# A change to a kernel

A Trainium2 kernel in raw Bass. Each change is traced through the code before it is run; then its result is given, and at the end why.

## The inputs

The reference program's inputs, by name, type and shape:

~~~text
x: float32 [50000, 64]
src: int32 [25000]
dst: int32 [25000]
edge_attr_64: float32 [25000, 64]
L0_gnn_u: float32 [16, 16]
L0_gnn_W1: float32 [144, 256]
L0_gnn_b1: float32 [256]
L0_gnn_W2: float32 [256, 64]
L0_gnn_b2: float32 [64]
L1_gnn_W1: float32 [64, 64]
L1_gnn_a_src1: float32 [64]
L1_gnn_a_dst1: float32 [64]
L1_gnn_b1: float32 [64]
L1_gnn_W2: float32 [64, 64]
L1_gnn_a_src2: float32 [64]
L1_gnn_a_dst2: float32 [64]
L1_gnn_b2: float32 [64]
~~~

## The kernel

This version passes the check below. Parts that the changes do not touch are left out, as marked.

~~~python
from contextlib import ExitStack
import concourse.bass as bass
from concourse import mybir
from concourse.alu_op_type import AluOpType as ALU
F32 = mybir.dt.float32
BF16 = mybir.dt.bfloat16
I32 = mybir.dt.int32
ACT = mybir.ActivationFunctionType
AX = mybir.AxisListType
P = 128
BIG = 1.0e30
EPS = 1e-5
SLOPE = 0.2
N = 50000
E = 25000
D = 64
HID = 256
ROW = D + 2
J = 8
CH = P * J
CHUNKS = -(-N // CH)
LAST = N - CH
SHIFT = (CHUNKS - 1) * CH - LAST
EC = -(-E // P)
EPARTS = 4
EW = EC // EPARTS
FULLP = E // EC
RESTC = E - FULLP * EC
# ... lines 29 to 35 stand in the diff
EARLY_ZEROS = 6
SETUP_ZEROS = 14
AGG_ROWS = -(-(PADROW + 1) // (P * ZERO_DMAS)) * P * ZERO_DMAS
ZERO_ROWS = AGG_ROWS // (P * ZERO_DMAS)
SKIP = 1 << 16
def wait(eng, sem, value):
    if isinstance(value, int) and value <= 0:
        return
    eng.wait_ge(sem, value)
def steps(eng, count, lead, unroll, body, tail, ahead=0):
    trips = (count - 1 - ahead) // unroll
    for t in range(lead):
        body(t, t)
    with eng.Fori(lead // unroll, trips) as r:
        for b in range(unroll):
            body(r * unroll + b, b)
    for t in range(trips * unroll, count + tail):
        body(t, t)
def chunk_base(t):
    return min(t * CH, LAST) if isinstance(t, int) else t * CH
def flat(dram, start, rows, width):
    f = dram.rearrange("n c -> (n c)")
    return f[bass.ds(start * width, P * rows * width)].rearrange("(p f) -> p f", p=P)
class Mem:
    def __init__(self, nc, ctx, tag):
        self.nc, self.ctx, self.tag = nc, ctx, tag
        self.sems = []
    def sb(self, name, shape, dt=F32):
        return self.ctx.enter_context(self.nc.sbuf_tensor(f"{name}_{self.tag}", shape, dt))
    def ps(self, name, shape):
        return self.ctx.enter_context(self.nc.psum_tensor(f"{name}_{self.tag}", shape, F32))
    def sem(self, name):
        self.sems.append(self.ctx.enter_context(self.nc.semaphore(f"{name}_{self.tag}")))
        return self.sems[-1]
    def block(self):
        numbers = sorted(s.num for s in self.sems)
        def clear():
            start = numbers[0]
            for a, b in zip(numbers, numbers[1:] + [None]):
                if b != a + 1:
                    self.nc.gpsimd.sem_clear(range(start, a + 1))
# ... lines 77 to 82 stand in the diff
        QP = P // EPARTS
        key_i = tmp.sb("key_i", [P, EC + 1], I32)
        src_i = tmp.sb("src_i", [P, EC], I32)
        key = tmp.sb("key", [P, EC + 1])
        falls = tmp.sb("falls", [P, EC])
        anyfall = tmp.sb("anyfall", [P, 1])
        ones = tmp.sb("ones", [P, P])
        half = tmp.sb("half", [P, P])
        flag = tmp.sb("flag", [1, 1], I32)
        row_i = tmp.sb("row_i", [P, QP * EC], I32)
        row = tmp.sb("row", [P, QP * EC])
        junk = tmp.sb("junk", [P, QP * EC])
        seen = tmp.sb("seen", [P, EC])
        count = tmp.sb("count", [P, EPARTS + 1, EC])
        place = tmp.sb("place", [P, EC])
        place_i = tmp.sb("place_i", [P, EC], I32)
        ps_f = tmp.ps("ps_f", [P, 512])
        sem = tmp.sem
        filled, keys_in, srcs_in, copied = sem("filled"), sem("keys_in"), sem("srcs_in"), sem("copied")
        half_set, keyed, falls_found, falls_summed, flag_set = (sem(n) for n in (
            "half_set", "keyed", "falls_found", "falls_summed", "flag_set"))
        row_filled, row_in, row_ready, counted, tied, placed = (sem(n) for n in (
            "row_filled", "row_in", "row_ready", "counted", "tied", "placed"))
        zero_ready = sem("zero_ready")
        ctx.enter_context(nc.allow_non_contiguous_dma(reason="one key of each partition"))
        block = tmp.block()
        @block.sync
        def _(sp):
            sp.wait_ge(filled, 1)
            sp.dma_start(key_i[0:FULLP, 0:EC], W["dst"][0:FULLP * EC].rearrange("(p c) -> p c", c=EC)).then_inc(keys_in, 16)
            sp.dma_start(key_i[FULLP:FULLP + 1, 0:RESTC],
                         W["dst"][FULLP * EC:E].rearrange("(p c) -> p c", p=1)).then_inc(keys_in, 16)
            sp.dma_start(key_i[0:FULLP - 1, EC:EC + 1],
                         W["dst"][EC:FULLP * EC].rearrange("(p c) -> p c", c=EC)[:, 0:1]).then_inc(keys_in, 16)
            sp.dma_start(key_i[FULLP - 1:FULLP, EC:EC + 1],
                         W["dst"][FULLP * EC:FULLP * EC + 1].rearrange("(p c) -> p c", p=1)).then_inc(keys_in, 16)
            for name in ("dst", "src"):
                sp.dma_start(W[f"{name}_ordered"][0:FULLP * EC].rearrange("(p c) -> p c", c=EC),
                             W[name][0:FULLP * EC].rearrange("(p c) -> p c", c=EC)).then_inc(copied, 16)
                sp.dma_start(W[f"{name}_ordered"][FULLP * EC:E].rearrange("(p c) -> p c", p=1),
                             W[name][FULLP * EC:E].rearrange("(p c) -> p c", p=1)).then_inc(copied, 16)
            sp.wait_ge(copied, 16 * 4)
            sp.wait_ge(flag_set, 1)
            unordered = sp.value_load(flag[0:1, 0:1], min_val=0, max_val=P)
            with sp.If(unordered > 0):
                sp.dma_start(src_i[0:FULLP, :], W["src"][0:FULLP * EC].rearrange("(p c) -> p c", c=EC)).then_inc(srcs_in, 16)
                sp.dma_start(src_i[FULLP:FULLP + 1, 0:RESTC],
                             W["src"][FULLP * EC:E].rearrange("(p c) -> p c", p=1)).then_inc(srcs_in, 16)
                for part in range(EPARTS):
                    wait(sp, row_ready, 2 * part)
                    first, n = part * QP * EC, QP * EC
                    if part == EPARTS - 1:
                        sp.wait_ge(row_filled, 1)
                        n = E - first
                    sp.dma_start(row_i[:, 0:n], W["dst"][first:first + n].partition_broadcast(P)).then_inc(row_in, 16)
        @block.scalar
        def _(act):
# ... lines 140 to 147 stand in the diff
            pe.wait_ge(falls_found, 2)
            nc.tensor.matmul(ps_f[:, 0:1], ones[:], anyfall[:], start=True, stop=True).then_inc(falls_summed, 1)
        @block.vector
        def _(dve):
            dve.wait_ge(keys_in, 16 * 4)
            nc.vector.tensor_copy(key[:], key_i[:]).then_inc(keyed, 1)
            dve.wait_ge(keyed, 1)
            nc.vector.tensor_tensor(falls[:], key[:, 0:EC], key[:, 1:EC + 1], ALU.is_gt).then_inc(falls_found, 1)
            dve.wait_ge(falls_found, 1)
            nc.vector.tensor_reduce(anyfall[:], falls[:], AX.X, ALU.max).then_inc(falls_found, 1)
            dve.wait_ge(falls_summed, 1)
            nc.vector.tensor_copy(flag[:], ps_f[0:1, 0:1]).then_inc(flag_set, 1)
            dve.wait_ge(flag_set, 1)
            unordered = dve.value_load(flag[0:1, 0:1], min_val=0, max_val=P)
            with dve.If(unordered > 0):
                dve.wait_ge(half_set, 1)
                dve.wait_ge(filled, 3)
                for part in range(EPARTS):
                    dve.wait_ge(row_in, 16 * part + 16)
                    wait(dve, counted, EC * part)
                    nc.vector.tensor_copy(row[:], row_i[:]).then_inc(row_ready, 1)
                    dve.wait_ge(row_ready, 2 * part + 1)
                    view = row[:].rearrange("p (q c) -> p q c", c=EC)
                    nc.vector.tensor_tensor(view, view, half[:, part * QP:part * QP + QP].unsqueeze(2).to_broadcast([P, QP, EC]),
                                            ALU.subtract).then_inc(row_ready, 1)
                    dve.wait_ge(row_ready, 2 * part + 2)
                    if part == EPARTS - 2:
                        nc.vector.memset(row_i[:], N).then_inc(row_filled, 1)
                    def lower(c):
                        nc.vector.scalar_tensor_tensor(
                            out=junk[:], in0=row[:], scalar=key[:, bass.ds(c, 1)], in1=ones[:, 0:1].to_broadcast([P, QP * EC]),
                            op0=ALU.is_lt, op1=ALU.mult, accum_out=count[:, part, bass.ds(c, 1)]).then_inc(counted, 1)
                    wait(dve, counted, EC * part)
                    lower(0)
                    with dve.Fori(1, EC) as c:
# ... lines 183 to 201 left out
        def _(pool):
            nc.gpsimd.memset(key_i[:], N).then_inc(filled, 1)
            nc.gpsimd.memset(src_i[:], 0).then_inc(filled, 1)
            nc.gpsimd.memset(ones[:], 1.0).then_inc(filled, 1)
            nc.gpsimd.memset(half[:], 0.5).then_inc(filled, 1)
            nc.gpsimd.memset(con["zero"][:], 0.0).then_inc(zero_ready, 1)
            pool.wait_ge(filled, 4)
            nc.gpsimd.affine_select(out=half[:], in_=half[:], compare_op=ALU.is_gt, fill=0.0, base=0,
                                    pattern=[[-1, P]], channel_multiplier=1).then_inc(half_set, 1)
            pool.wait_ge(flag_set, 1)
            unordered = pool.value_load(flag[0:1, 0:1], min_val=0, max_val=P)
            with pool.If(unordered > 0):
                pool.wait_ge(copied, 16 * 4)
                pool.wait_ge(srcs_in, 16 * 2)
                pool.wait_ge(placed, 2)
                for name, tile in (("dst", key_i), ("src", src_i)):
                    for c in range(EC):
                        nc.gpsimd.indirect_dma_start(
                            out=W[f"{name}_ordered"].rearrange("(n o) -> n o", o=1),
                            out_offset=bass.IndirectOffsetOnAxis(ap=place_i[:, c:c + 1], axis=0),
                            in_=tile[:, c:c + 1], in_offset=None, bounds_check=E - 1,
                            oob_is_err=False).then_inc(con["reordered"], 16)
                pool.wait_ge(con["reordered"], 16 * 2 * EC)
def setup(nc, mem, con, W):
    with ExitStack() as ctx:
        tmp = Mem(nc, ctx, "setup")
        io392 = tmp.sb("io392", [P, J * CHUNKS], I32)
        dumi = tmp.sb("dumi", [P, GROUPS, GT], I32)
        piota = tmp.sb("piota", [P, 1], I32)
        ones = tmp.sb("ones", [P, P])
        srcc = tmp.sb("srcc", [P, GROUPS * GT], I32)
        di = tmp.sb("di", [P, EC + 2], I32)
        q = tmp.sb("q", [P, 12, EC])
        qi = tmp.sb("qi", [P, 6, EC], I32)
        nend = tmp.sb("nend", [P, 4])
# ... lines 237 to 244 stand in the diff
        def _(pool):
            nc.gpsimd.memset(ones[:], 1.0).then_inc(filled, 1)
            nc.gpsimd.memset(con["bd1"][:], 0.0).then_inc(filled, 1)
            nc.gpsimd.memset(con["bd2"][:], 0.0).then_inc(filled, 1)
            nc.gpsimd.memset(di[:], N).then_inc(filled, 1)
            nc.gpsimd.memset(con["srcg"][:], 0).then_inc(filled, 1)
            nc.gpsimd.memset(srcc[:], PADROW).then_inc(filled, 1)
            nc.gpsimd.iota(io392[:], pattern=[[1, J * CHUNKS]], base=0, channel_multiplier=0).then_inc(filled, 1)
            nc.gpsimd.iota(dumi[:], pattern=[[0, GROUPS], [P, GT]], base=N, channel_multiplier=1).then_inc(filled, 1)
            nc.gpsimd.iota(piota[:], pattern=[[0, 1]], base=0, channel_multiplier=1).then_inc(filled, 1)
            pool.wait_ge(filled, 9)
            nc.gpsimd.affine_select(out=con["ident"][:], in_=ones[:], compare_op=ALU.is_equal, fill=0.0, base=0,
                                    pattern=[[1, P]], channel_multiplier=-1).then_inc(pooled, 1)
            nc.gpsimd.affine_select(out=con["later"][:], in_=ones[:], compare_op=ALU.is_gt, fill=0.0, base=0,
                                    pattern=[[1, P]], channel_multiplier=-1).then_inc(pooled, 1)
            nc.gpsimd.affine_select(out=con["earlier"][:], in_=ones[:], compare_op=ALU.is_gt, fill=0.0, base=0,
                                    pattern=[[-1, P]], channel_multiplier=1).then_inc(pooled, 1)
            nc.gpsimd.tensor_copy(con["iota"][:], io392[:]).then_inc(pooled, 1)
            nc.gpsimd.tensor_copy(con["dummy"][:], dumi[:].rearrange("p g i -> p (g i)")).then_inc(pooled, 1)
            nc.gpsimd.tensor_copy(con["pidx"][:], piota[:]).then_inc(pooled, 1)
            nc.gpsimd.memset(con["nzrows"][:], 0.0).then_inc(pooled, 1)
            pool.wait_ge(pooled, 7)
            nc.gpsimd.memset(con["nzrows"][:, :, ROW - 1:ROW], -BIG).then_inc(pooled, 1)
        @block.sync
        def _(sp):
            sp.wait_ge(filled, 6)
            main = (GROUPS - 1) * GE
            src_g = W["src"][0:main].rearrange("(g p i) -> p g i", p=P, i=GT)
            sp.dma_start(srcc[:, 0:(GROUPS - 1) * GT].rearrange("p (g i) -> p g i", i=GT), src_g).then_inc(edge_loaded, 16)
            sp.dma_start(srcc[0:LASTE // GT, (GROUPS - 1) * GT:],
                         W["src"][main:E].rearrange("(p i) -> p i", i=GT)).then_inc(edge_loaded, 16)
            sp.dma_start(di[0:FULLP, 1:EC + 1], W["dst_ordered"][0:FULLP * EC].rearrange("(p c) -> p c", c=EC)).then_inc(edge_loaded, 16)
            sp.dma_start(di[FULLP:FULLP + 1, 1:RESTC + 1],
                         W["dst_ordered"][FULLP * EC:E].rearrange("(p c) -> p c", p=1)).then_inc(edge_loaded, 16)
            sp.dma_start(di[1:FULLP + 1, 0:1], W["dst_ordered"][0:FULLP * EC].rearrange("(p c) -> p c", c=EC)[:, EC - 1:EC]).then_inc(edge_loaded, 16)
            sp.dma_start(di[0:FULLP - 1, EC + 1:EC + 2],
                         W["dst_ordered"][EC:FULLP * EC].rearrange("(p c) -> p c", c=EC)[:, 0:1]).then_inc(edge_loaded, 16)
            sp.dma_start(di[FULLP - 1:FULLP, EC + 1:EC + 2],
                         W["dst_ordered"][FULLP * EC:FULLP * EC + 1].rearrange("(p c) -> p c", p=1)).then_inc(edge_loaded, 16)
            sp.dma_start(con["srcg"][0:FULLP, :], W["src_ordered"][0:FULLP * EC].rearrange("(p c) -> p c", c=EC)).then_inc(edge_loaded, 16)
            sp.dma_start(con["srcg"][FULLP:FULLP + 1, 0:RESTC],
                         W["src_ordered"][FULLP * EC:E].rearrange("(p c) -> p c", p=1)).then_inc(edge_loaded, 16)
        @block.scalar
# ... lines 288 to 294 stand in the diff
            pe.wait_ge(dve_step, 1)
            nc.tensor.matmul(ps_f[:, 0:P], q[:, 0, EC - 1:EC].to_broadcast([P, P]), con["ident"][:],
                             start=True, stop=True).then_inc(ends_spread, 1)
        @block.vector
        def _(dve):
            count = [0]
            def link(ins):
                count[0] += 1
                ins.then_inc(dve_step, 1)
                dve.wait_ge(dve_step, count[0])
            dve.wait_ge(edge_loaded, 16 * 9)
            dve.wait_ge(pooled, 8)
            d = di[:, 1:EC + 1]
            key, prv, nxt, t0, t1, same, endf, lead, t2 = (q[:, k, :] for k in range(9))
            link(nc.vector.tensor_copy(key, d))
            link(nc.vector.tensor_copy(con["lastkey"][:], key[:, EC - 1:EC]))
            link(nc.vector.tensor_copy(prv, di[:, 0:EC]))
            link(nc.vector.tensor_copy(nxt, di[:, 2:EC + 2]))
            link(nc.vector.tensor_tensor(same, key, prv, ALU.is_equal))
            link(nc.vector.tensor_tensor(endf, key, nxt, ALU.not_equal))
            link(nc.vector.memset(t0, 1.0))
            link(nc.vector.memset(t0[:, 0:1], 0.0))
            link(nc.vector.tensor_tensor(con["same"][:], same, t0, ALU.mult))
            link(nc.vector.tensor_scalar(con["cut"][:], con["same"][:], BIG, -BIG, ALU.mult, ALU.add))
            link(nc.vector.tensor_tensor(t1[:, 0:1], prv[:, 0:1], con["pidx"][:], ALU.add))
            link(nc.vector.tensor_scalar(t1[:, 1:2], con["pidx"][:], 0.5, None, ALU.is_ge))
            link(nc.vector.tensor_scalar(lead, key, prv[:, 0:1], t1[:, 1:2], ALU.is_equal, ALU.mult))
            link(nc.vector.tensor_tensor(con["leadend"][:], lead, endf, ALU.mult))
            link(nc.vector.tensor_tensor(t2, endf, con["leadend"][:], ALU.subtract))
            link(nc.vector.tensor_scalar(t0, t2, -float(SKIP), float(SKIP), ALU.mult, ALU.add))
            link(nc.vector.tensor_tensor(con["rowidx"][:], t0, key, ALU.add))
            link(nc.vector.tensor_reduce(nend[:, 0:1], con["leadend"][:], AX.X, ALU.add))
            link(nc.vector.tensor_scalar(nend[:, 1:2], nend[:, 0:1], -float(SKIP), float(SKIP), ALU.mult, ALU.add))
            link(nc.vector.tensor_tensor(con["leadidx"][:], nend[:, 1:2], key[:, 0:1], ALU.add))
            link(nc.vector.tensor_scalar(t0, key, float((CHUNKS - 1) * CH), float(SHIFT), ALU.is_ge, ALU.mult))
# ... lines 330 to 339 left out
            dve.wait_ge(ends_spread, 1)
# ... lines 341 to 345 left out
def sum_edges(nc, con, W):
    with ExitStack() as ctx:
        tmp = Mem(nc, ctx, "agg")
# ... lines 349 to 361 left out
        sem = tmp.sem
        keys_in, attr_in = [sem("keys_in0"), sem("keys_in1")], [sem("attr_in0"), sem("attr_in1")]
# ... lines 364 to 382 left out
                 (con["b2row"][:], W["b2"].partition_broadcast(P)), (con["gb2row"][:], W["gb2"].partition_broadcast(P))]
        for l in range(2):
            w, bd = W[f"gW{l + 1}"], con[f"bd{l + 1}"]
            for h in range(2):
                loads += [(wst[D * h:D * h + D, l, :], w), (bd[D * h:D * h + D, ROW * h:ROW * h + D], w)]
            loads += [(av[:, l, 0:1], W[f"as{l + 1}"].rearrange("(n o) -> n o", o=1)),
                      (av[:, l, 1:2], W[f"ad{l + 1}"].rearrange("(n o) -> n o", o=1))]
        loads += [(con["gb1col"][D * h:D * h + D, :], W["gb1"].rearrange("(n o) -> n o", o=1)) for h in range(2)]
        ctx.enter_context(nc.allow_non_contiguous_dma(reason="vectors as columns"))
        block = tmp.block()
        attr = W["ea"].rearrange("n c -> (n c)")
        def groups(eng, body):
            steps(eng, GROUPS, ALONE, 2, body, 0)
        def landed(g, b):
            return 16 * (g // 2 + 1) if isinstance(g, int) else 8 * (g - b) + 16
        def adds(g, b):
            return 16 * GT * (g // 2 + 1) if isinstance(g, int) else 8 * GT * (g - b) + 16 * GT
        @block.sync
        def _(sp):
            def body(g, b):
                b %= 2
                wait(sp, eq_built, GT * (g - 1))
                if not isinstance(g, int) or g < GROUPS - 1:
                    sp.dma_start(krow[:, b], W["src"][bass.ds(g * GE, GE)].partition_broadcast(P)).then_inc(keys_in[b], 16)
                else:
                    wait(sp, padded, 2)
                    sp.dma_start(krow[:, b, 0:LASTE], W["src"][E - LASTE:E].partition_broadcast(P)).then_inc(keys_in[b], 16)
                wait(sp, part0_out, g - 1)
                wait(sp, rest1_out, g - 1)
                if not isinstance(g, int) or g < GROUPS - 1:
                    sp.dma_start(ea[:, b].rearrange("p i c -> p (i c)"),
                                 attr[bass.ds(g * GE * D, GE * D)].rearrange("(p f) -> p f", p=P)).then_inc(attr_in[b], 16)
                else:
                    sp.dma_start(ea[0:LASTE // GT, b].rearrange("p i c -> p (i c)"),
                                 attr[(E - LASTE) * D:E * D].rearrange("(p f) -> p f", f=GT * D)).then_inc(attr_in[b], 16)
# ... lines 418 to 423 stand in the diff
            nc.vector.memset(onec[:], 1.0).then_inc(ones_set, 1)
            def indices(g, b):
                dve.wait_ge(counted, g + 1)
                wait(dve, idx_out, g - 1)
                nc.vector.scalar_tensor_tensor(out=away[:, b], in0=ps_d[b][:, 0:GT], scalar=0.5,
                                               in1=con["dumdiff"][:, bass.ds(g * GT, GT)], op0=ALU.is_ge,
                                               op1=ALU.mult).then_inc(away_out, 1)
                dve.wait_ge(away_out, g + 1)
                wait(dve, added[b], adds(g, b) - 16 * GT)
                nc.vector.tensor_tensor(idx[:, b], away[:, b], con["srckey"][:, bass.ds(g * GT, GT)],
                                        ALU.add).then_inc(idx_out, 1)
            def body(g, b):
                b %= 2
                if isinstance(g, int) and g == GROUPS - 1:
                    dve.wait_ge(eq_built, GT * (g - 1))
                    dve.wait_ge(part0_out, g - 1)
                    dve.wait_ge(rest1_out, g - 1)
                    nc.vector.memset(krow[:, b], PADROW).then_inc(padded, 1)
                    nc.vector.memset(ea[:, b], 0.0).then_inc(padded, 1)
                if not isinstance(g, int) or g < GROUPS:
                    dve.wait_ge(keys_in[b], landed(g, b))
                    wait(dve, summed, g - 1)
                    for j in range(GT):
                        nc.vector.tensor_scalar(eq[:, b, j], krow[:, b].rearrange("p (m i) -> p i m", i=GT),
                                                con["srckey"][:, bass.ds(g * GT + j, 1)], None,
                                                ALU.is_equal).then_inc(eq_built, 1)
                        if j == 1:
                            dve.wait_ge(part0_out, g + 1)
                            dve.wait_ge(attr_in[b], landed(g, b))
                            wait(dve, rest2_out, g - 1)
                            nc.vector.tensor_tensor(rest[:, b, 0], ea[:, b], part[:, b, 0],
                                                    ALU.subtract).then_inc(rest1_out, 1)
                    dve.wait_ge(part1_out, g + 1)
                    dve.wait_ge(rest1_out, g + 1)
                    wait(dve, part2_out, g - 1)
# ... lines 459 to 467 left out
                if not isinstance(g, int) or g >= 1:
                    indices(g - 1, 1 - b)
            steps(dve, GROUPS, ALONE, 2, body, 1)
        @block.tensor
        def _(pe):
# ... lines 473 to 480 left out
                pe.wait_ge(diag_built, g + 1)
                wait(pe, away_out, g - 1)
                for i in range(GT):
                    for j in range(i + 1):
                        mm = nc.tensor.matmul(ps_d[b][:, i:i + 1], diag[:, b, i] if j == i else eq[:, b, j, i], onec[:],
                                              start=(j == 0), stop=(j == i))
                mm.then_inc(counted, 1)
                pe.wait_ge(part2_out, g + 1)
                wait(pe, sums_out, g - 1)
                for i in range(GT):
                    for j in range(GT):
                        for v in range(3):
                            mm = nc.tensor.matmul(ps_t[b][:, i, 0:D], eq[:, b, j, i], part[:, b, v, j],
                                                  start=(j == 0 and v == 0), stop=(j == GT - 1 and v == 2))
                mm.then_inc(summed, 1)
            groups(pe, body)
            pe.wait_ge(w_loaded, 16 * len(loads))
            for m in range(2):
                mm = nc.tensor.matmul(ps_u[:, m:m + 1], w1u[:, m * P:m * P + P], u0[:, :], start=True, stop=True)
            mm.then_inc(u_done, 1)
            for l in range(2):
                mm = nc.tensor.transpose(ps_w[0:D, l * P:l * P + P], wst[:, l, :], con["ident"][:])
            mm.then_inc(w_turned, 1)
            pe.wait_ge(w_copied, 1)
            for l in range(2):
                mm = nc.tensor.matmul(ps_u[:, 4 + 2 * l:6 + 2 * l], wT[:, l, :], av[:, l, :], start=True, stop=True)
            mm.then_inc(wa_done, 1)
        @block.scalar
        def _(act):
            def sums(g, b):
                act.wait_ge(summed, g + 1)
                wait(act, added[b], adds(g, b) - 16 * GT)
                nc.scalar.copy(tot[:, b], ps_t[b][:, :, 0:D]).then_inc(sums_out, 1)
            def body(g, b):
                b %= 2
                if not isinstance(g, int) or g < GROUPS:
# ... lines 517 to 533 stand in the diff
                    nc.scalar.copy(part[:, b, 2], rest[:, b, 1]).then_inc(part2_out, 1)
                if not isinstance(g, int) or g >= 1:
                    sums(g - 1, 1 - b)
            steps(act, GROUPS, ALONE, 2, body, 1)
            act.wait_ge(w_loaded, 16 * len(loads))
            act.wait_ge(u_done, 1)
            for m in range(2):
                nc.scalar.activation(con["hbias"][:, m:m + 1], ps_u[:, m:m + 1], ACT.Identity, bias=b1c[:, m:m + 1])
            act.wait_ge(w_turned, 1)
            nc.scalar.copy(wT[:].rearrange("p l k -> p (l k)"), ps_w[0:D, 0:2 * P]).then_inc(w_copied, 1)
            act.wait_ge(wa_done, 1)
            for l, bd in enumerate(("bd1", "bd2")):
                for h in range(2):
                    nc.scalar.copy(con[bd][D * h:D * h + D, ROW * h + D:ROW * h + ROW],
                                   ps_u[D * h:D * h + D, 4 + 2 * l:6 + 2 * l])
        @block.gpsimd
        def _(pool):
            def body(g, b):
# ... lines 552 to 558 stand in the diff
                if alone and g > 0:
                    pool.wait_ge(added[1 - b], adds(g - 1, 1 - b))
                pool.nop(nofuse=True)
                for i in range(GT):
                    nc.gpsimd.indirect_dma_start(
# ... lines 564 to 570 stand in the diff
                pool.wait_ge(added[b], 16 * GT * ((GROUPS + 1 - b) // 2))
def mlp(nc, con, W):
    with ExitStack() as ctx:
        tmp = Mem(nc, ctx, "mlp")
        NX = 4
        xt = tmp.sb("xt", [P, NX, J, D])
        xb = tmp.sb("xb", [P, NX, J, D])
        xc = tmp.sb("xc", [P, 2, J, D])
        sq = tmp.sb("sq", [P, J, D])
        hx = tmp.sb("hx", [P, 2, J, 2 * D])
        agg1 = tmp.sb("agg1", [P, 2, J, D])
        hxT = tmp.sb("hxT", [P, 2, CH])
        hid = tmp.sb("hid", [P, 2, 2, CH])
        x1 = tmp.sb("x1", [P, 2, J, D])
        x1o = tmp.sb("x1o", [P, 2, J, D])
        yc = tmp.sb("yc", [P, 2, J, D])
        sqy = tmp.sb("sqy", [P, J, D])
        h1 = tmp.sb("h1", [P, 2, J, D])
        h1T = tmp.sb("h1T", [P, CH // 2])
        tt = tmp.sb("tt", [P, 2, J, ROW])
        st = tmp.sb("st", [P, 2, 5, J])
        eps = tmp.sb("eps", [P, 1])
        invd = tmp.sb("invd", [P, J])
        mlpT = tmp.sb("mlpT", [P, 4, P])
        ps_x = tmp.ps("ps_x", [P, 4, P])
        ps_h = [tmp.ps(f"ps_h{m}", [P, 512]) for m in range(2)]
        ps_y = tmp.ps("ps_y", [P, 512])
        ps_o = tmp.ps("ps_o", [P, 4, P])
        ps_n = tmp.ps("ps_n", [P, 4, P])
        ps_t = tmp.ps("ps_t", [P, 4, 256])
        sem = tmp.sem
        x_in = [sem(f"x_in{k}") for k in range(NX)]
        agg_in = [sem(f"agg_in{k}") for k in range(2)]
        agg1_in = [sem(f"agg1_in{k}") for k in range(2)]
        agg_ready = sem("agg_ready")
# ... lines 606 to 621 left out
        def within(t):
            return not isinstance(t, int) or 0 <= t < CHUNKS
        def run(eng, body, ahead=0):
            steps(eng, CHUNKS, 8, 4, body, 3, ahead)
        def sems16(t, k, every):
            return 16 * (t // every + 1) if isinstance(t, int) else (16 // every) * (t - k % every) + 16
        @block.sync
        def _(sp):
            def load_x(s, k):
                wait(sp, xb_ready, s - 3)
                wait(sp, x_centred, s - 3)
                sp.dma_start(xt[:, k % 4].rearrange("p j c -> p (j c)"),
                             flat(W["x"], chunk_base(s), J, D)).then_inc(x_in[k % 4], 16)
            def body(s, k):
                if isinstance(s, int) and s == 0:
                    load_x(0, 0)
                if not isinstance(s, int) or s + 1 < CHUNKS:
                    load_x(s + 1, k + 1)
                if within(s):
                    wait(sp, hx_turned, 2 * (s - 1))
                    aggr = W["agg"][0].rearrange("n c -> (n c)")[bass.ds(chunk_base(s) * D, CH * D)]
# ... lines 643 to 645 left out
                    sp.dma_start(agg1[:, k % 2].rearrange("p j c -> p (j c)"),
                                 flat(W["agg"][1], chunk_base(s), J, D)).then_inc(agg1_in[k % 2], 16)
# ... lines 648 to 650 left out
                if within(t):
                    tb = (k - 3) % 2
                    if isinstance(t, int) and t == CHUNKS - 1:
                        sp.wait_ge(x1_saved[1 - tb], 16 * (CHUNKS // 2))
                    sp.wait_ge(x1o_ready, t + 1)
                    sp.dma_start(flat(W["x1"], chunk_base(t), J, D),
                                 x1o[:, tb].rearrange("p j c -> p (j c)")).then_inc(x1_saved[tb], 16)
            def save_table(t, k):
                tb = k % 2
                if isinstance(t, int) and t == CHUNKS - 1:
                    sp.wait_ge(t_saved[1 - tb], 16 * (CHUNKS // 2))
                sp.wait_ge(t_out, t + 1)
                sp.dma_start(flat(W["tab"], chunk_base(t), J, ROW),
# ... lines 664 to 670 left out
        def _(dve):
# ... lines 672 to 713 left out
        def _(pool):
            nc.gpsimd.memset(invd[:], 1.0 / D).then_inc(invd_set, 1)
            pool.wait_ge(invd_set, 1)
            def body(s, k):
# ... lines 718 to 733 left out
                if within(t):
                    wait(pool, x1_saved[c], 16 * (t // 2) if isinstance(t, int) else 8 * (t - c))
# ... lines 736 to 747 left out
        def _(act):
            act.wait_ge(eps_set, 1)
            def body(s, k):
# ... lines 751 to 792 left out
                if within(t):
# ... lines 794 to 797 left out
                    wait(act, t_saved[c], 16 * (t // 2) if isinstance(t, int) else 8 * (t - c))
# ... lines 799 to 804 left out
        def _(pe):
# ... lines 806 to 859 left out
def edge_attention(nc, con, W, tag, first):
    with ExitStack() as ctx:
# ... lines 862 to 880 left out
        sem = tmp.sem
# ... lines 882 to 885 left out
        dve_step, joined = sem("dve_step"), sem("joined")
# ... lines 887 to 891 left out
        def _(sp):
            if first:
                for k in range(NZ_DMAS):
                    sp.dma_start(flat(W["nz"], k * P * nz_rows, nz_rows, ROW),
                                 con["nzrows"][:].rearrange("p r c -> p (r c)")).then_inc(nz_set, 16)
        @block.gpsimd
        def _(pool):
# ... lines 899 to 917 left out
        def _(pe):
# ... lines 919 to 939 left out
        def _(dve):
# ... lines 941 to 962 left out
            def link(ins, wait_for_it=True):
                count[0] += 1
                ins.then_inc(dve_step, 1)
                if wait_for_it:
                    dve.wait_ge(dve_step, count[0])
            dve.wait_ge(picked, EC)
            link(nc.vector.memset(m[:, 0:1], -BIG))
            for k in range(EPARTS):
# ... lines 971 to 995 left out
                if k:
                    dve.wait_ge(dve_step, count[0])
# ... lines 998 to 1019 left out
        def _(act):
# ... lines 1021 to 1029 left out
def merge(nc, con, W, tag, last):
    with ExitStack() as ctx:
# ... lines 1032 to 1047 left out
        sem = tmp.sem
# ... lines 1049 to 1054 left out
        def within(t):
            return not isinstance(t, int) or 0 <= t < UNITS
        def chunks_of(t):
            return 1 if isinstance(t, int) and t == UNITS - 1 else UC
        def unit_dram(dram, t, width):
            n = chunks_of(t)
            start = LAST if isinstance(t, int) and t == UNITS - 1 else t * (UC * CH)
# ... lines 1062 to 1066 left out
        def run(eng, body):
# ... lines 1068 to 1070 left out
            with eng.Fori(2, trips) as r:
# ... lines 1072 to 1078 left out
        def _(sp):
# ... lines 1080 to 1087 left out
        def save(act, t, c, dram, tile, width):
            if isinstance(t, int) and t == UNITS - 1:
# ... lines 1090 to 1092 left out
        def _(dve):
# ... lines 1094 to 1144 left out
        def _(pool):
# ... lines 1146 to 1157 left out
        def _(act):
# ... lines 1159 to 1193 left out
        if not last:
            @block.tensor
            def _(pe):
                def turn(t, k, i):
                    c = (k - 1) % NB
                    m = UC * t + i
                    if i == 0:
                        pe.wait_ge(merged, t + 1)
                    wait(pe, gT_out, m - 1)
                    for a in range(4):
                        mm = nc.tensor.transpose(ps_n[i % 2][:, a, :],
                                                 g[:, c, i * J + 2 * a:i * J + 2 * a + 2].rearrange("p j c -> p (j c)"),
                                                 con["ident"][:])
                    mm.then_inc(turned, 1)
                def body(s, k, r):
                    t = s - 1
                    if within(t):
                        n = chunks_of(t)
                        turn(t, k, 0)
                        for i in range(n):
                            m = UC * t + i
                            if i + 1 < n:
                                turn(t, k, i + 1)
                            pe.wait_ge(gT_out, m + 1)
                            wait(pe, ad_out, m - 1)
                            for a in range(4):
                                mm = nc.tensor.matmul(ps_t[i % 2][:, a, 0:2 * ROW], gT[:, i % 2, a * P:a * P + P],
                                                      con["bd2"][:], start=True, stop=True)
                            mm.then_inc(t_done, 1)
                run(pe, body)
def graph_kernel(nc, W):
    with ExitStack() as ctx:
        mem = Mem(nc, ctx, "all")
        shapes = dict(zero=[P, AGG_ROWS // P // ZERO_DMAS * D], ident=[P, P], later=[P, P], earlier=[P, P],
                      iota=[P, J * CHUNKS], dummy=[P, GROUPS * GT], pidx=[P, 1], nzrows=[P, CHUNKS * J // 14, ROW],
                      bd1=[P, 2 * ROW], bd2=[P, 2 * ROW], w1=[P, HID], w2=[P, 2, D], hbias=[P, 2], b2row=[P, D],
                      gb2row=[P, D], gb1col=[P, 1], lastkey=[P, 1], same=[P, EC], cut=[P, EC], leadend=[P, EC],
                      lo=[P, EC], joins=[P, P], nojoin=[P, P], srckey=[P, GROUPS * GT], dumdiff=[P, GROUPS * GT],
                      ad=[P, J * CHUNKS])
        con = {n: mem.sb(n, s) for n, s in shapes.items()}
# ... lines 1234 to 1240 stand in the diff
                      lead_saved=mem.sem(f"lead_saved{l}")) for l in range(2)]
        W["agg"] = [nc.dram_tensor(f"agg_table{k}", (AGG_ROWS, D), F32).ap() for k in range(2)]
        for name in ("src", "dst"):
            W[f"{name}_ordered"] = nc.dram_tensor(f"{name}_ordered", (E,), I32).ap()
        W["x1"] = nc.dram_tensor("x1_table", (N, D), F32).ap()
        W["tab"] = nc.dram_tensor("att_table1", (N, ROW), F32).ap()
        W["nz"] = nc.dram_tensor("nz_table", (CHUNKS * CH, ROW), F32).ap()
        tab2 = nc.dram_tensor("att_table2", (N, ROW), F32).ap()
        W["tab2"] = tab2
        order_edges(nc, con, W)
        setup(nc, mem, con, W)
        sum_edges(nc, con, W)
        mlp(nc, con, W)
        edge_attention(nc, con | swdge[0], W, "att1", True)
        merge(nc, con, W, "merge1", False)
        W["tab"] = tab2
        edge_attention(nc, con | swdge[1], W, "att2", False)
        merge(nc, con, W, "merge2", True)
_INS = {'x': 'x', 'src': 'src', 'dst': 'dst', 'edge_attr_64': 'ea', 'L0_gnn_u': 'u', 'L0_gnn_W1': 'W1', 'L0_gnn_b1': 'b1',
        'L0_gnn_W2': 'W2', 'L0_gnn_b2': 'b2', 'L1_gnn_W1': 'gW1', 'L1_gnn_a_src1': 'as1', 'L1_gnn_a_dst1': 'ad1',
        'L1_gnn_b1': 'gb1', 'L1_gnn_W2': 'gW2', 'L1_gnn_a_src2': 'as2', 'L1_gnn_a_dst2': 'ad2', 'L1_gnn_b2': 'gb2'}
def kernel(**inputs):
    import numpy as _np
    import concourse.bacc as _bacc
    from concourse import mybir as _mybir
    from concourse.bass_utils import run_bass_kernel_spmd as _run
    nc = _bacc.Bacc("TRN2", target_bir_lowering=False, num_devices=1)
    arrays, args = {}, {}
    for name, short in _INS.items():
        a = _np.ascontiguousarray(inputs[name])
        arrays[f"in_{name}_dram"] = a
        args[short] = nc.dram_tensor(f"in_{name}_dram", a.shape, _mybir.dt.from_np(a.dtype), kind="ExternalInput").ap()
    args["out"] = nc.dram_tensor("out_0_dram", (N, D), _mybir.dt.float32, kind="ExternalOutput").ap()
    graph_kernel(nc, args)
    r = _run(nc, [arrays], core_ids=[0])
    return r.results[0]["out_0_dram"]
~~~

## The check

Each version is built for the chip and then run in the instruction-level simulator with its race detector on. The run must end, and the outputs must be finite and agree with the reference within bounds. A version can fail by a data race, a semaphore race, a deadlock, NaN or inf, wrong values, a read of memory that it has not written, or a refusal by the build. The simulator fills memory that was never written with NaN and refuses most reads of bytes that still belong to an earlier tile. The race detector takes semaphore waits and drains, with what follows from them, as order. Queue order serves between TensorE's matmuls and transposes, except in the row-tile case below; on another engine it does not order a compute instruction's write after an earlier compute instruction's read, whatever the distance. It also counts as data races, when nothing orders them, two engines on one PSUM bank and 32-partition quadrant, reads included; two matmuls from different row tiles of one tiling mode into one bank and quadrant; and two Pool instructions in which different Q7 cores both read or both write the same 16 partitions, the cores being counted from each operand's start partition. A wait on an engine's compute instruction covers its earlier compute instructions. Most reads of SBUF or PSUM bytes last written under another tensor's name are refused, padding included.

## Change 1, to the kernel above

~~~diff
--- before.py
+++ after.py
@@ -29,7 +29,7 @@
 GT = 4
 GE = P * GT
 GROUPS = -(-E // GE)
-ALONE = 4
+ALONE = 6
 LASTE = E - (GROUPS - 1) * GE
 PADROW = N + GE
 ZERO_DMAS = 24
@@ -77,6 +77,9 @@
                     start = b
         self.ctx.callback(clear)
         return self.ctx.enter_context(self.nc.Block())
+def zero_part(eng, con, W, table, v):
+    eng.dma_start(flat(W["agg"][table], v * P * ZERO_ROWS, ZERO_ROWS, D),
+                  con["zero"][:]).then_inc(con["agg_zeroed"][table][v % 2], 16)
 def order_edges(nc, con, W):
     with ExitStack() as ctx:
         tmp = Mem(nc, ctx, "order")
@@ -140,8 +143,7 @@
             act.wait_ge(zero_ready, 1)
             act.wait_ge(keys_in, 16 * 4)
             for k in range(EARLY_ZEROS):
-                act.dma_start(flat(W["agg"][0], k * P * ZERO_ROWS, ZERO_ROWS, D),
-                              con["zero"][:]).then_inc(con["agg_zeroed"][0], 16)
+                zero_part(act, con, W, 0, k)
         @block.tensor
         def _(pe):
             pe.wait_ge(filled, 3)
@@ -237,8 +239,7 @@
         ps_f = tmp.ps("ps_f", [P, 512])
         sem = tmp.sem
         pooled, filled = sem("pooled"), sem("filled")
-        edge_loaded, table_zeroed = sem("edge_loaded"), con["agg_zeroed"][0]
-        dve_step, ends_spread = sem("dve_step"), sem("ends_spread")
+        edge_loaded, dve_step, ends_spread = sem("edge_loaded"), sem("dve_step"), sem("ends_spread")
         ctx.enter_context(nc.allow_non_contiguous_dma(reason="a few hundred single keys, vectors as columns"))
         block = tmp.block()
         @block.gpsimd
@@ -288,7 +289,7 @@
         def _(act):
             act.wait_ge(edge_loaded, 16 * 9)
             for k in range(EARLY_ZEROS, SETUP_ZEROS):
-                act.dma_start(flat(W["agg"][0], k * P * ZERO_ROWS, ZERO_ROWS, D), con["zero"][:]).then_inc(table_zeroed, 16)
+                zero_part(act, con, W, 0, k)
         @block.tensor
         def _(pe):
             pe.wait_ge(pooled, 1)
@@ -418,6 +419,11 @@
                 if isinstance(g, int) and 1 <= g < ALONE:
                     for to, of in loads[len(loads) * (g - 1) // (ALONE - 1):len(loads) * g // (ALONE - 1)]:
                         sp.dma_start(to, of).then_inc(w_loaded, 16)
+                    zeros = [(0, v) for v in range(SETUP_ZEROS, ZERO_DMAS)] if g == 1 else []
+                    zeros += [(1, v) for v in range(ZERO_DMAS * (g - 1) // (ALONE - 1), ZERO_DMAS * g // (ALONE - 1))]
+                    for table, v in zeros:
+                        wait(sp, con["agg_zeroed"][table][v % 2], 16 * (v // 2))
+                        zero_part(sp, con, W, table, v)
             groups(sp, body)
         @block.vector
         def _(dve):
@@ -517,17 +523,6 @@
                     act.wait_ge(attr_in[b], landed(g, b))
                     wait(act, summed, g - 1)
                     nc.scalar.copy(part[:, b, 0], ea[:, b]).then_inc(part0_out, 1)
-                    if isinstance(g, int) and g < ALONE:
-                        if g == 0:
-                            act.wait_ge(attr_in[1], 16)
-                            for v in range(SETUP_ZEROS, ZERO_DMAS):
-                                act.dma_start(flat(W["agg"][0], v * P * ZERO_ROWS, ZERO_ROWS, D),
-                                              con["zero"][:]).then_inc(con["agg_zeroed"][0], 16)
-                        third = ZERO_DMAS // 3
-                        for v in range(third + (ZERO_DMAS - third) * (g - 1) // (ALONE - 1) if g else 0,
-                                       third + (ZERO_DMAS - third) * g // (ALONE - 1)):
-                            act.dma_start(flat(W["agg"][1], v * P * ZERO_ROWS, ZERO_ROWS, D),
-                                          con["zero"][:]).then_inc(con["agg_zeroed"][1], 16)
                     act.wait_ge(rest1_out, g + 1)
                     nc.scalar.copy(part[:, b, 1], rest[:, b, 0]).then_inc(part1_out, 1)
                     act.wait_ge(rest2_out, g + 1)
@@ -552,7 +547,8 @@
                 b %= 2
                 alone = isinstance(g, int) and g < ALONE
                 if isinstance(g, int) and g == 0:
-                    pool.wait_ge(con["agg_zeroed"][0], 16 * ZERO_DMAS)
+                    for k in range(2):
+                        pool.wait_ge(con["agg_zeroed"][0][k], 16 * ZERO_DMAS // 2)
                 pool.wait_ge(sums_out, g + 1)
                 pool.wait_ge(idx_out, g + 1)
                 wait(pool, added[b], adds(g, b) - 16 * GT)
@@ -564,7 +560,8 @@
                         out=W["agg"][0 if alone else b], out_offset=bass.IndirectOffsetOnAxis(ap=idx[:, b, i:i + 1], axis=0),
                         in_=tot[:, b, i], in_offset=None, compute_op=ALU.add).then_inc(added[b], 16)
                 if isinstance(g, int) and g == ALONE - 1:
-                    pool.wait_ge(con["agg_zeroed"][1], 16 * ZERO_DMAS)
+                    for k in range(2):
+                        pool.wait_ge(con["agg_zeroed"][1][k], 16 * ZERO_DMAS // 2)
                     pool.wait_ge(added[b], adds(g, b))
             groups(pool, body)
             for b in range(2):
@@ -1234,7 +1231,7 @@
         con.update(onehot=mem.sb("onehot", [P, EC, P], BF16), identb=mem.sb("identb", [P, P], BF16),
                    high4=mem.sb("high4", [P, 4, EC // 4], BF16), laterb=mem.sb("laterb", [P, P], BF16), srcg=mem.sb("srcg", [P, EC], I32),
                    rowidx=mem.sb("rowidx", [P, EC], I32), leadidx=mem.sb("leadidx", [P, 1], I32),
-                   agg_zeroed=[mem.sem(f"agg_zeroed{k}") for k in range(2)])
+                   agg_zeroed=[[mem.sem(f"agg_zeroed{table}_{k}") for k in range(2)] for table in range(2)])
         con["reordered"] = mem.sem("reordered")
         con["added"] = [mem.sem(f"added{k}") for k in range(2)]
         swdge = [dict(gathered=[mem.sem(f"gathered{l}_{k}") for k in range(EPARTS)], scattered=mem.sem(f"scattered{l}"),
~~~

### Trace

1. The diff, hunk by hunk.
- `ALONE` goes from 4 to 6: the lead of `steps` in `sum_edges`, the share of `loads` per trip, and the groups that add only into table 0.
- New `zero_part`: one DMA of `con["zero"]` into part v of `W["agg"][table]`, incrementing `agg_zeroed[table][v % 2]`.
- `order_edges`, ACT: parts 0..5 of table 0 go through it.
- `setup`: the name `table_zeroed` goes; ACT sends parts 6..13 through `zero_part`.
- `sum_edges`, SP: in trips 1..5 it zeroes table 0 parts 14..23 and all of table 1, with a wait before each.
- `sum_edges`, ACT: the old zeroing goes, with its `act.wait_ge(attr_in[1], 16)`.
- Pool: each wait for a zeroed table becomes two waits for half the count.
- `graph_kernel`: `agg_zeroed` becomes two lists of two semaphores.

2. Constants. GROUPS = ceil(25000/512) = 49, and PADROW = 50512. P * ZERO_DMAS = 3072, and ceil(50513/3072) = 17, so AGG_ROWS = 52224 and ZERO_ROWS = 17. A part is 2176 rows. Part 23 starts at row 50048 and ends at 52224, exactly the table's end. `con["zero"]` is [128, 17*64], the shape that `flat` yields. `AGG_ROWS` does not depend on ALONE.

3. Does the lead of 6 fit `steps`? `trips = 48 // 2 = 24`. The lead runs 0..5, `Fori(3, 24)` runs groups 6..47, and the rest is 48 (and 49 where tail is 1). Since 6 is even, b still equals g's parity. At the first loop trip `landed(6, 0)` = 8*6 + 16 = 64 = 16*(6//2 + 1), and `adds(6, 0)` = 32*6 + 64 = 256, the integer form's value. For DVE's `indices(g-1, 1-b)` at g = 6, group 5 gives 32*4 + 64 = 192, which agrees too. No seam at the handover.

4. Are all parts issued once? Table 0: 0..5 in `order_edges`, 6..13 in `setup`, `range(14, 24)` at g = 1. Table 1 by `24*(g-1)//5 .. 24*g//5`: 0..3, 4..8, 9..13, 14..18, 19..23. That is 24 each. Each parity gets 12 increments of 16, or 192, and Pool waits for `16 * ZERO_DMAS // 2` = 192. `loads` is cut by the same fractions, from 0 to len(loads) at g = 5, so `w_loaded` still reaches `16 * len(loads)`.

5. Can one of SP's waits be met by different increments? For v = 14, `wait(sp, con["agg_zeroed"][0][0], 112)`: the even parts 0, 2, ..., 12 are seven DMAs, 112 in all, and no other even part has been issued, so the wait needs every one. v = 15 needs the seven odd ones. v = 16 needs 128, i.e. part 14 too, and part 16 is issued only after. v = 23 needs 16*11 = 176. In table 1, v = 0 and 1 have wait value 0 and are skipped; v = 2 needs 16, from part 0 alone; v = 19 at g = 5 needs 144, from the nine odd parts before it. From there on one DMA per semaphore is in flight. The earlier ACT parts share a semaphore in flight, but nobody waits on an intermediate value of them. The Trainium skill, under DMA, warns that a count filled by two DMAs in flight on one semaphore can pass early; here every threshold equals the sum of everything issued, so that warning does not bite.

6. SP now reads `con["zero"]`, a new reader on this engine. Pool writes it in `order_edges` with `zero_ready`, which ACT waited for, not SP. What orders it for SP? In `setup`, SP does `sp.wait_ge(filled, 6)`, an increment of Pool memsets that come later in Pool's stream, and a wait on these covers that engine's earlier compute instructions. No printed line writes `con["zero"]` again. Ordered.

7. Can the new SP waits close a cycle? Pool at g = 0 waits for table 0, supplied by SP at g = 1. SP's g = 1 has `eq_built` at 0, `part0_out` at 0 and `rest1_out` at 0, all skipped, so it depends on DMAs only. Pool at g = 5 waits for table 1, whose last parts SP issues at g = 5 after `eq_built` 16, `part0_out` 4, `rest1_out` 4. Those are DVE and ACT work up to group 3. DVE's group 3 is preceded by `indices(1, 1)` in body(2) and `indices(2, 0)` only after its own comparisons in body(3); the latter needs `added[0]` = 64, from Pool's group 0, already supplied by g = 1. ACT's `sums` needs adds of the same or earlier groups. Pool groups 0..4 never wait for table 1. No cycle appears.

8. The removed ACT block. Its `attr_in[1]` wait guarded only the start of zeroing. ACT still has `act.wait_ge(attr_in[b], landed(g, b))` before reading `ea`. Could SP's second increment of `attr_in[1]` (g = 3) overtake readers? SP first waits `part0_out` 2 and `rest1_out` 2, so ACT and DVE have passed their waits for group 1. Unaffected.

9. Adds against zeroing and against each other. Groups 0..5 go to table 0 after both 192 waits. For g = 1..5 Pool waits `added[1 - b]` for the preceding group; at g = 5 it also waits `added[1]` at adds(5, 1) = 192, groups 1, 3 and 5. Then g = 6 on table 0 waits `added[0]` >= 256 - 64 = 192, groups 0, 2 and 4. So group 6 overlaps no earlier add into table 0. Group 7 is the first on table 1, after Pool's waits for both halves of table 1. Group 8 waits for 6, group 9 for 7. At the end `added` is awaited at 64*25 and 64*24, matching 25 even and 24 odd groups.

10. Does the final zeroing reach later readers? SP itself does not wait for parts 22 and 23, but Pool's pair of waits does, before any add into table 1, and Pool's final `added` waits follow. The end of the path into `mlp` (the `agg_ready` lines) is left out; the printed handover out of `sum_edges` keeps the same Pool waits.

11. Build side. The two added names, `agg_zeroed0_0` to `agg_zeroed1_1`, are distinct, and two more semaphores are small against the 256 on the core, of which some are reserved. They sit in `mem`, whose `block` is not called in the printed lines, so no clear touches them. Plain SBUF-to-DRAM copies on SP are legal. The printed users of `agg_zeroed` index it with both table and parity; the removed `table_zeroed` has no printed user left. Left-out lines cannot be checked for either name.

12. Weighing. No fault was found. The riskiest new access is SP's chain of zeroing writes sharing two semaphores with ACT's earlier ones; `wait(sp, con["agg_zeroed"][table][v % 2], 16 * (v // 2))` keeps every threshold exact, and Pool's two 192 waits order the adds after it. The forecast is a pass, with a residual risk in left-out lines.

Verdict before the run: it passes the check (chance of passing: 90 in 100).

### Result

The version passed the check.

## Why change 1 passed

A near version failed with a semaphore race:

~~~text
SemaphoreRace: SP (I-1642) waits for semaphore $100 agg_zeroed0_all >= 208, which can be met by Activation (I-89) (incremented it to 16), Activation (I-90) (incremented it to 32), Activation (I-91) (incremented it to 48), Activation (I-92) (incremented it to 64), Activation (I-93) (incremented it to 80), Activation (I-94) (incremented it to 96), Activation (I-1527) (incremented it to 112), Activation (I-1528) (incremented it to 128), Activation (I-1529) (incremented it to 144), Activation (I-1530) (incremented it to 160), Activation (I-1531) (incremented it to 176), Activation (I-1532) (incremented it to 192), Activation (I-1533) (incremented it to 208) and also by Activation (I-90) (increme [cut]
~~~

From that version to this one (the hunks that bear on the fault; 3 others are left out):

~~~diff
--- before.py
+++ after.py
@@ -78,4 +78,7 @@
         self.ctx.callback(clear)
         return self.ctx.enter_context(self.nc.Block())
+def zero_part(eng, con, W, table, v):
+    eng.dma_start(flat(W["agg"][table], v * P * ZERO_ROWS, ZERO_ROWS, D),
+                  con["zero"][:]).then_inc(con["agg_zeroed"][table][v % 2], 16)
 def order_edges(nc, con, W):
     with ExitStack() as ctx:
@@ -141,6 +144,5 @@
             act.wait_ge(keys_in, 16 * 4)
             for k in range(EARLY_ZEROS):
-                act.dma_start(flat(W["agg"][0], k * P * ZERO_ROWS, ZERO_ROWS, D),
-                              con["zero"][:]).then_inc(con["agg_zeroed"][0], 16)
+                zero_part(act, con, W, 0, k)
         @block.tensor
         def _(pe):
@@ -289,5 +290,5 @@
             act.wait_ge(edge_loaded, 16 * 9)
             for k in range(EARLY_ZEROS, SETUP_ZEROS):
-                act.dma_start(flat(W["agg"][0], k * P * ZERO_ROWS, ZERO_ROWS, D), con["zero"][:]).then_inc(table_zeroed, 16)
+                zero_part(act, con, W, 0, k)
         @block.tensor
         def _(pe):
@@ -422,7 +423,6 @@
                     zeros += [(1, v) for v in range(ZERO_DMAS * (g - 1) // (ALONE - 1), ZERO_DMAS * g // (ALONE - 1))]
                     for table, v in zeros:
-                        wait(sp, con["agg_zeroed"][table], 16 * (v - 1))
-                        sp.dma_start(flat(W["agg"][table], v * P * ZERO_ROWS, ZERO_ROWS, D),
-                                     con["zero"][:]).then_inc(con["agg_zeroed"][table], 16)
+                        wait(sp, con["agg_zeroed"][table][v % 2], 16 * (v // 2))
+                        zero_part(sp, con, W, table, v)
             groups(sp, body)
         @block.vector
@@ -1230,5 +1232,5 @@
                    high4=mem.sb("high4", [P, 4, EC // 4], BF16), laterb=mem.sb("laterb", [P, P], BF16), srcg=mem.sb("srcg", [P, EC], I32),
                    rowidx=mem.sb("rowidx", [P, EC], I32), leadidx=mem.sb("leadidx", [P, 1], I32),
-                   agg_zeroed=[mem.sem(f"agg_zeroed{k}") for k in range(2)])
+                   agg_zeroed=[[mem.sem(f"agg_zeroed{table}_{k}") for k in range(2)] for table in range(2)])
         con["reordered"] = mem.sem("reordered")
         con["added"] = [mem.sem(f"added{k}") for k in range(2)]
~~~

The riskiest point is SP's pacing wait before each zeroing DMA, because ACT's fourteen earlier zeroing DMAs raise the same counters. `wait(sp, con["agg_zeroed"][table][v % 2], 16 * (v // 2))` asks, at every v, for exactly the sum of all increments issued so far on that parity's semaphore. At v = 14 that is 112, the seven even parts 0 to 12. No subset can reach the value, so only one set of increments meets it.

The near version kept one semaphore per table and waited `16 * (v - 1)`. At v = 14 this is 208, while ACT's 6 + 8 DMAs raise 224: any thirteen of fourteen would do. The message shows it: I-1642 waits `agg_zeroed0_all >= 208`, met by thirteen listed increments "and also by" another set. The text is cut there; the second set begins with I-90, so it seems to leave out I-89, where the first leaves out the last of ACT's fourteen.

The rule, that different increments must not be able to meet one wait, comes from the check and the message. The Trainium skill's DMA page gives the ground: DMAs in flight finish independently, so a shared count can fill early.

Pool's table waits are exact too: two of 192 now, one of 384 before. Hence the near fault lay in SP's pacing alone, on the printed lines.

On a chip. No chip run of this version is shown, and a pass in the simulator leaves that open.

The trace in hindsight. The forecast was right. Step 5 decided it: its thresholds of 112, 128, 176 and 144 recount correctly, and each equals everything issued before on that semaphore.

Step 7 says "ACT's `sums` needs adds of the same or earlier groups". The wait `adds(g, b) - 16 * GT` reaches only to group g - 2; needing the same group would have been a cycle, since Pool waits `sums_out, g + 1` first. Step 11 says "The two added names"; four new names replace two, a net growth of two semaphores.

The pass settles the open doubt of steps 10 and 11 for the check: the left-out handover to `mlp` and any left-out user of the changed names. Those two steps rested partly on such lines.

To carry over. When a wait paces several DMAs on one semaphore, check that its value equals the sum of all increments that can have been issued by then, or that each increment it does not count is ordered after the wait or after the increments it counts; otherwise a value one DMA lower can be met by different subsets, and splitting by parity makes a lag of two DMAs exact.
